# A change to a kernel

A Trainium2 kernel in raw Bass. Each change is traced through the code before it is run; then its result is given, and at the end why.

## The inputs

From the reference program:

~~~python
kernel_name = 'mk_gnn_preln_d2_gnn_r8_9fa53c'
~~~

The reference program's inputs, by name, type and shape:

~~~text
x: float32 [6250, 128]
src: int32 [206250]
dst: int32 [206250]
edge_attr_128: float32 [206250, 128]
edge_attr_4: float32 [206250, 4]
L0_gnn_t_emb: float32 [512]
L0_gnn_c1_w1: float32 [260, 128]
L0_gnn_c1_b1: float32 [128]
L0_gnn_c1_g: float32 [128]
L0_gnn_c1_bt: float32 [128]
L0_gnn_c1_w2: float32 [128, 128]
L0_gnn_c1_b2: float32 [128]
L0_gnn_c2_w1: float32 [260, 128]
L0_gnn_c2_b1: float32 [128]
L0_gnn_c2_g: float32 [128]
L0_gnn_c2_bt: float32 [128]
L0_gnn_c2_w2: float32 [128, 128]
L0_gnn_c2_b2: float32 [128]
L0_gnn_tm_w: float32 [512, 128]
L0_gnn_tm_b: float32 [128]
L0_gnn_n1_g: float32 [128]
L0_gnn_n1_b: float32 [128]
L0_gnn_n2_g: float32 [128]
L0_gnn_n2_b: float32 [128]
L0_gnn_qw: float32 [128, 128]
L0_gnn_qb: float32 [128]
L0_gnn_kw: float32 [128, 128]
L0_gnn_kb: float32 [128]
L0_gnn_vw: float32 [128, 128]
L0_gnn_vb: float32 [128]
L0_gnn_ew: float32 [4, 8]
L0_gnn_eb: float32 [8]
L0_gnn_ow: float32 [128, 128]
L0_gnn_ob: float32 [128]
L0_gnn_an_g: float32 [128]
L0_gnn_an_b: float32 [128]
L1_gnn_W_src: float32 [128, 128]
L1_gnn_W_dst: float32 [128, 128]
L1_gnn_W_edge: float32 [128, 128]
L1_gnn_attn_src: float32 [4, 32]
L1_gnn_attn_dst: float32 [4, 32]
L1_gnn_attn_edge: float32 [4, 32]
~~~

## The kernel

This version passes the check below. Parts that the changes do not touch are left out, as marked.

~~~python
import numpy as np
from contextlib import ExitStack
import concourse.bass as bass
from concourse import mybir
F32, BF16, I32 = mybir.dt.float32, mybir.dt.bfloat16, mybir.dt.int32
ALU, ACT, AX = mybir.AluOpType, mybir.ActivationFunctionType, mybir.AxisListType
ACT_ENGINE, SP_ENGINE = mybir.EngineType.Activation, mybir.EngineType.SP
P = 128
N = 6250
E = 206250
NBLK = -(-N // P)
NP = NBLK * P
NW = NP + P
GB = 7
NGRP = NBLK // GB
HALVES = ((0, 4), (4, GB))
AHEAD = 2
GS = 3
FB = 5
RANKED = ((0, 25), (25, NBLK))
GW = GB * P
QT = 4
TB = 16
BQ = TB // QT
QE, EB = QT * P, TB * P
NBATCH = -(-E // EB)
# ... lines 27 to 30 left out
RB = 3
# ... lines 32 to 34 left out
TP = TC * P
# ... lines 36 to 38 left out
H0, D0 = 8, 16
H1, D1 = 4, 32
# ... lines 41 to 59 left out
def settle(eng, passed):
    eng.sem_inc(passed, 1)
# ... lines 62 to 68 left out
def over(eng, sem, g, back=0):
    eng.wait_ge(sem, g + AHEAD + 1 - back)
class Chain:
    def __init__(self, eng, sem, base=0):
        self.eng, self.sem, self.base, self.n = eng, sem, base, 0
    def __call__(self, ins):
        self.n += 1
        ins.then_inc(self.sem, 1)
        self.eng.wait_ge(self.sem, self.base + self.n)
def bc(ap, shape):
    return ap.to_broadcast(shape)
def rsqrt(nc, link, x, y, a):
    yi, xi = y.bitcast(I32), x.bitcast(I32)
    link(nc.vector.tensor_scalar(yi, xi, 1, None, ALU.logical_shift_right))
    link(nc.vector.tensor_scalar(yi, yi, -1.0, MAGIC, ALU.mult, ALU.add))
    for _ in range(3):
# ... lines 85 to 95 stand in the diff
    link(nc.vector.tensor_tensor(hg, hg, bc(rstd.unsqueeze(2), [P, G, D0]), ALU.mult))
    link(nc.vector.tensor_tensor(h[:, :, :], h[:, :, :], bc(gamma.unsqueeze(1), [P, GB, P]), ALU.mult))
def layer_norm(nc, link, passed, out, x, parts, stats, mean, rstd, tmp):
    mean, rstd, tmp = mean[:, 0:GB], rstd[:, 0:GB], tmp[:, 0:GB]
    for b in range(GB):
        ins = nc.vector.bn_stats(parts[:, b, :], x[:, b, :])
    link(ins)
    settle(nc.vector, passed)
    for b in range(GB):
        ins = nc.vector.bn_aggr(stats[:, b, :], parts[:, b, :])
    link(ins)
    link(nc.vector.tensor_scalar(mean, stats[:, :, 1], EPS, None, ALU.add))
    rsqrt(nc, link, mean, rstd, tmp)
    for b in range(GB):
        ins = nc.vector.tensor_scalar(out[:, b, :], x[:, b, :], stats[:, b, 0:1], rstd[:, b:b + 1], ALU.subtract, ALU.mult)
    link(ins)
class Stage:
# ... lines 113 to 122 left out
    def sb(self, name, shape, dt=F32):
        return self.ctx.enter_context(self.nc.sbuf_tensor(f"{self.name}_{name}", shape, dt))
    def ps(self, name, shape):
        return self.ctx.enter_context(self.nc.psum_tensor(f"{self.name}_{name}", shape, F32))
    def sem(self, name):
        s = self.nc.alloc_semaphore(f"{self.name}_{name}")
        self.sems.append(s)
        return s
def prepare(nc, w, C, D, R):
    with Stage(nc, "prep") as st:
# ... lines 133 to 154 left out
        mean = st.sb("mean", [P, 16])
        wg = st.sb("wg", [P, 3, P])
        attn = st.sb("attn", [P, 3])
# ... lines 158 to 163 left out
        edges_loaded, loaded, stored = st.sem("edges_loaded"), st.sem("loaded"), st.sem("stored")
# ... lines 165 to 195 left out
        EDGE_LOADS, LOADS = 16 * len(edge_loads), 16 * len(loads)
        block = st.ctx.enter_context(nc.Block())
        @block.sync
        def _(sp):
            sp.wait_ge(padded, 1)
            for dst, src in edge_loads:
                sp.dma_start(dst, src).then_inc(edges_loaded, 16)
            sp.wait_ge(weights_padded, 3)
            for dst, src in loads[0::2]:
                sp.dma_start(dst, src).then_inc(loaded, 16)
            sp.wait_ge(pool_made, 1)
            for name in ("a1", "a2", "q"):
                sp.dma_start(D[name][NP:NW, :], zero[:, 0:P]).then_inc(stored, 16)
            sp.dma_start(D["ed"][NP:NW, :], zero[:, 0:NS]).then_inc(stored, 16)
            sp.wait_ge(cols_made, 1)
            sp.dma_start(D["cols"], rel_c[:, :, :]).then_inc(stored, 16)
            sp.wait_ge(places_made, 1)
            sp.dma_start(D["places"], rel_q[:, :]).then_inc(stored, 16)
            sp.wait_ge(mask_made, 1)
            sp.dma_start(D["mask"].rearrange("(q t) e -> q t e", t=TQ), mask[:, :, :]).then_inc(stored, 16)
            sp.wait_ge(stored, 16 * 7)
        @block.gpsimd
        def _(pool):
# ... lines 219 to 232 left out
            pool.affine_select(out=head[:, :], in_=head[:, :], compare_op=ALU.is_ge, fill=0.0,
                               base=0, pattern=[[-D1, H1]], channel_multiplier=1).then_inc(pool_made, 1)
            for n, (first, width) in enumerate(((0, D0), (0, D1), (H1, D1))):
                e = C["expand"][:, n, :]
                pool.affine_select(out=e, in_=e, compare_op=ALU.is_ge, fill=0.0, base=width * (MR + first),
                                   pattern=[[1, P]], channel_multiplier=-width).then_inc(pool_made, 1)
# ... lines 239 to 248 left out
            pool.affine_select(out=head[:, :], in_=head[:, :], compare_op=ALU.is_ge, fill=0.0,
                               base=D1 - 1, pattern=[[D1, H1]], channel_multiplier=-1).then_inc(pool_made, 1)
            for n, (first, width) in enumerate(((0, D0), (0, D1), (H1, D1))):
                e = C["expand"][:, n, :]
                pool.affine_select(out=e, in_=e, compare_op=ALU.is_ge, fill=0.0, base=width - 1 - width * (MR + first),
                                   pattern=[[-1, P]], channel_multiplier=width).then_inc(pool_made, 1)
# ... lines 255 to 260 left out
        def _(act):
            act.wait_ge(weights_padded, 3)
            for dst, src in loads[1::2]:
                act.dma_start(dst, src).then_inc(loaded, 16)
            act.wait_ge(loaded, LOADS)
            act.activation(temb[:, :], temb[:, :], ACT.Silu).then_inc(temb_ready, 1)
        @block.tensor
        def _(pe):
            pe.wait_ge(loaded, LOADS)
            pe.wait_ge(temb_ready, 1)
            for c in range(4):
                mm = nc.tensor.matmul(p_te[0:1, 0:P], temb[:, c:c + 1], tmw[:, c, :], start=c == 0, stop=c == 3)
            mm.then_inc(te_ready, 1)
            pe.wait_ge(te_row_made, 1)
            pe.wait_ge(pool_made, 26)
            nc.tensor.matmul(p_teb[:, 0:P], C["ones"][0:1, :], te_row[:, :], start=True, stop=True).then_inc(teb_ready, 1)
            pe.wait_ge(abd_made, 1)
            for n in range(3):
                nc.tensor.transpose(p_w[:, n * P:(n + 1) * P], wg[:, n, :], C["ident"][:, :])
                mm = nc.tensor.matmul(p_a[:, n * H1:(n + 1) * H1], wg[:, n, :], abd[:, n, :], start=True, stop=True)
            mm.then_inc(wt_ready, 1)
            pe.wait_ge(centred_made, 1)
            for n, (name, width) in enumerate((("wc1", P), ("wc2", P), ("we", H0))):
                mm = nc.tensor.matmul(p_rep[:, n * P:n * P + width], spread[:, :], C[name][:, :], start=True, stop=True)
            mm.then_inc(rep_ready, 1)
        @block.vector
        def _(dve):
            link = Chain(dve, chain)
            wide = [P, NBLK, NBATCH]
# ... lines 290 to 308 left out
            dve.sem_inc(cols_made, 1)
# ... lines 310 to 312 left out
            dve.sem_inc(places_made, 1)
# ... lines 314 to 316 left out
            dve.sem_inc(mask_made, 1)
            dve.wait_ge(loaded, LOADS)
# ... lines 319 to 321 left out
            centred = [(row(C, "ob"), P, 1), (C["wo"][:, :], P, 1)]
# ... lines 323 to 330 left out
            dve.sem_inc(centred_made, 1)
            dve.wait_ge(te_ready, 1)
            link(nc.vector.tensor_tensor(te_row[:, :], p_te[0:1, 0:P], tmb[:, :], ALU.add))
            dve.sem_inc(te_row_made, 1)
# ... lines 335 to 337 left out
            dve.sem_inc(abd_made, 1)
            dve.wait_ge(teb_ready, 1)
            link(nc.vector.tensor_copy(C["te"][:, :], p_teb[:, 0:P]))
# ... lines 341 to 352 left out
def row(C, name):
    return C["rows"][:, ROWS.index(name), :]
# ... lines 355 to 359 left out
def conv_edges(nc, l, w, C, D, acc):
    a_table, b_table = D[f"a{l}"], D[f"b{l}"]
    gamma, beta = row(C, f"c{l}_g"), row(C, f"c{l}_bt")
# ... lines 363 to 365 left out
    with Stage(nc, f"conv{l}") as st:
# ... lines 367 to 377 left out
        sq = st.sb("sq", [P, 2, QE])
        var, tmp = st.sb("var", [P, TB * H0]), st.sb("tmp", [P, TB * H0])
        rstd = st.sb("rstd", [P, RB, TB * H0])
# ... lines 381 to 390 left out
        scaled, newton = st.sem("scaled"), st.sem("newton")
# ... lines 392 to 397 left out
        block = st.ctx.enter_context(nc.Block())
        @block.sync
        def _(sp):
            def fetch_starts(b):
                sp.dma_start(starts_in[:, b.c, :], w["n0_b"][:, bass.ds(b.i * TB, TB)]).then_inc(starts_landed[b.c], 16)
            def fetch(b, nxt, _):
# ... lines 404 to 409 left out
                for dst, src in ((idx[:, b.c, :], w["src_b"][0, :, bass.ds(b.i * TB, TB)]),
# ... lines 411 to 414 left out
                    sp.dma_start(dst, src).then_inc(meta_landed[b.c], 16)
# ... lines 416 to 430 left out
        def _(pool):
            def gather(b, *_):
                pool.wait_ge(meta_landed[b.c], (b.q + 1) * META)
                for k in range(BQ):
                    done(pool, z_ready, b.quad(k) - GQ + 1)
                    settle(pool, st.passed)
                    for t in range(QT):
                        pool.indirect_dma_start(
                            gath[:, b.c * BQ + k, t, :], None, b_table,
                            bass.IndirectOffsetOnAxis(ap=idx[:, b.c, k * QT + t:k * QT + t + 1], axis=0))\
                            .then_inc(gath_landed[b.c * BQ + k], 16)
            run_batches(pool, gather)
        @block.tensor
        def _(pe):
            pe.sem_inc(z_ready, HEAD)
            pe.sem_inc(sums_ready, HEAD)
# ... lines 447 to 489 left out
        def _(act):
            for s in (sq_ready, m_ready, sums_copied, added):
                act.sem_inc(s, HEAD)
            def square(b, k):
# ... lines 494 to 496 left out
                act.activation(sq[:, s2, :], z[(b.c * BQ + k) % ZQ][:, :], ACT.Square, scale=D0 ** -0.5).then_inc(sq_ready, 1)
# ... lines 498 to 531 left out
        def _(dve):
# ... lines 533 to 584 left out
            def scale(b, k):
# ... lines 586 to 634 left out
def attention_edges(nc, gat, w, C, D, acc, first, acc_e, first_e, small, first_small):
# ... lines 636 to 640 left out
    with Stage(nc, "gat" if gat else "attn") as st:
# ... lines 642 to 695 left out
        block = st.ctx.enter_context(nc.Block())
        @block.sync
        def _(sp):
# ... lines 699 to 704 left out
            def fetch(b, nxt, _):
# ... lines 706 to 740 left out
                sp.dma_start(n0[:, b.c, :], w["n0_b"][:, bass.ds(b.i * TB, TB)]).then_inc(late_landed[b.c], 16)
                sp.dma_start(mask[:, b.c, :],
                             D["mask"][bass.ds(b.i * TB, TB), :].unsqueeze(1).to_broadcast([TB, NS, P + 1])).then_inc(late_landed[b.c], 16)
                sp.dma_start(fold_table[bass.ds(b.i * FR, FR), :], zero[:, :]).then_inc(filled, 16)
# ... lines 745 to 749 left out
        def _(pool):
            def gather(b, *_):
                pool.wait_ge(early_landed[b.c], (b.q + 1) * EARLY)
                for k in range(BQ):
                    done(pool, val_ready, b.quad(k) - GQ + 1)
                    settle(pool, st.passed)
                    for t in range(QT):
                        pool.indirect_dma_start(
                            gath[:, b.c * BQ + k, t, :], None, table,
                            bass.IndirectOffsetOnAxis(ap=idx[:, b.c, k * QT + t:k * QT + t + 1], axis=0))\
                            .then_inc(gath_landed[b.c * BQ + k], 16)
            run_batches(pool, gather)
        @block.tensor
        def _(pe):
            for s in (scored, smalls_ready, sums_ready, sums_e_ready, logitT_ready, turned):
                pe.sem_inc(s, HEAD)
# ... lines 766 to 841 left out
        def _(act):
            for s in (edge_copied, ex_ready, small_copied, sums_copied, sums_e_copied, small_freed, sums_freed, sums_e_freed):
                act.sem_inc(s, HEAD)
# ... lines 845 to 894 left out
        def _(dve):
            for s in (hotT_ready, hot_ready, logit_ready, below_ready, sm_ready, val_ready, part_ready, parts_summed,
                      val_e_ready, maxima, logit_parts):
                dve.sem_inc(s, HEAD)
            if not gat:
                nc.vector.memset(ea[:, :, :], 0.0).then_inc(zeroed, 1)
                nc.vector.tensor_tensor(wblock[:, :, :], bc(C["wrep"][:, 2 * P:2 * P + H0].unsqueeze(1), [P, TB, H0]),
                                        bc(C["own"][:, :].unsqueeze(2), [P, TB, H0]), ALU.mult).then_inc(zeroed, 1)
# ... lines 903 to 926 left out
            def logits(b):
                if gat:
# ... lines 929 to 935 left out
                    nc.vector.tensor_tensor(logit[:, :, 0:H1], mine[:, :, 0:H1], g, ALU.add).then_inc(logit_parts, 1)
# ... lines 937 to 967 left out
            def weigh(b, k):
                g, s2, s12 = b.quad(k), k % 2, b.c * BQ + k
                done(dve, smalls_ready, g - 2 + 1)
                nc.vector.tensor_tensor(hot[:, s2, :, :], bc(C["iota_row"][:, :].unsqueeze(1), [P, QT, P]),
                                        bc(cols[:, b.c, k * QT:(k + 1) * QT].unsqueeze(2), [P, QT, P]), ALU.is_equal)\
                  .then_inc(hot_ready, 1)
                done(dve, sm_ready, 2 * (b.i + 1))
                wts = sm[:, b.c, k * QT:(k + 1) * QT, :]
                heads, width, v0 = (H1, D1, 0) if gat else (H0, D0, P)
                nc.vector.tensor_tensor(val[:, s2, :, :].rearrange("p t (h d) -> p t h d", d=width),
                                        gath[:, s12, :, v0:v0 + P].rearrange("p t (h d) -> p t h d", d=width),
                                        bc(wts[:, :, 0:heads].unsqueeze(3), [P, QT, heads, width]), ALU.mult)\
                  .then_inc(val_ready, 1)
                if gat:
                    nc.vector.tensor_tensor(val_e[:, s2, :, :].rearrange("p t (h d) -> p t h d", d=D1),
                                            edge[:, s12, :, 0:P].rearrange("p t (h d) -> p t h d", d=D1),
                                            bc(wts[:, :, H1:NS].unsqueeze(3), [P, QT, H1, D1]), ALU.mult)\
                      .then_inc(val_e_ready, 1)
# ... lines 986 to 1018 left out
def fold(nc, name, w, C, table, first, first_e, first_small, soft):
    with Stage(nc, name) as st:
# ... lines 1021 to 1031 left out
        loaded, chain, ex_ready, expanded, scaled = (st.sem(n) for n in ("loaded", "chain", "ex_ready", "expanded", "scaled"))
        below_ready, shares_ready, summed, turned, rows_ready = (
            st.sem(n) for n in ("below_ready", "shares_ready", "summed", "turned", "rows_ready"))
        stored = [st.sem(f"stored{n}") for n in range(FB)]
# ... lines 1036 to 1039 left out
        block = st.ctx.enter_context(nc.Block())
        @block.sync
        def _(sp):
            sp.dma_start(n0[:, :], w["n0_p"].to_broadcast([P, TP])).then_inc(loaded, 16)
        @block.vector
        def _(dve):
# ... lines 1046 to 1048 left out
            dve.wait_ge(loaded, 16)
            link(nc.vector.memset(same[:, 0:1], 0.0))
            link(nc.vector.tensor_tensor(same[:, 1:TP], n0[:, 1:TP], n0[:, 0:TP - 1], ALU.is_equal))
            if soft:
# ... lines 1053 to 1058 left out
                for c in range(CH):
# ... lines 1060 to 1064 left out
                    dve.sem_inc(scaled, 1)
                dve.wait_ge(shares_ready, 1)
# ... lines 1067 to 1071 left out
            dve.sem_inc(summed, 1)
            for c in range(TC):
                dve.wait_ge(turned, c + 1)
                if c >= FB:
                    dve.wait_ge(stored[c % FB], c // FB * 16)
                nc.vector.tensor_copy(rows[:, c % FB, :], p_t[c % 2][:, 0:W]).then_inc(rows_ready, 1)
        @block.scalar
        def _(act):
            if soft:
                act.wait_ge(below_ready, 1)
                act.activation(below[MR:SMW, :], below[MR:SMW, :], ACT.Exp).then_inc(ex_ready, 1)
                act.wait_ge(ex_ready, 1)
                act.copy(shares[:, :], below[MR:SMW, :]).then_inc(shares_ready, 1)
        @block.tensor
        def _(pe):
            if soft:
                pe.wait_ge(ex_ready, 1)
                for c in range(CH):
                    e = slice(c * 512, min(TP, (c + 1) * 512))
                    n = e.stop - e.start
                    if c >= 2:
                        pe.wait_ge(scaled, c - 1)
                    for i, lay in enumerate(soft):
                        mm = nc.tensor.matmul(p_f[i][c % 2][:, 0:n], C["expand"][MR:SMW, lay, :], below[MR:SMW, e],
                                              start=True, stop=True)
                    mm.then_inc(expanded, 1)
            pe.wait_ge(summed, 1)
            for c in range(TC):
                e = slice(c * P, (c + 1) * P)
                if c >= 2:
                    pe.wait_ge(rows_ready, c - 1)
                for i in range(len(parts)):
                    mm = nc.tensor.transpose(p_t[c % 2][:, i * P:(i + 1) * P], folded[i][:, e], C["ident"][:, :])
                if SW:
                    mm = nc.tensor.transpose(p_t[c % 2][:, len(parts) * P:W], small[0:SW, e], C["ident"][0:SW, 0:SW])
                mm.then_inc(turned, 1)
        @block.gpsimd
        def _(pool):
            for c in range(TC):
                pool.wait_ge(rows_ready, c + 1)
                pool.indirect_dma_start(table, bass.IndirectOffsetOnAxis(ap=C["fold_row"][:, c:c + 1], axis=0),
                                        rows[:, c % FB, :], None, bounds_check=NP - 1, oob_is_err=False)\
                    .then_inc(stored[c % FB], 16)
            for n in range(FB):
                pool.wait_ge(stored[n], (TC + FB - 1 - n) // FB * 16)
def blocks_of(table, g):
    return table[bass.ds(g * GW, GW), :].rearrange("(b p) c -> p b c", p=P)
def node_stage(nc, kind, w, C, D, cnt, acc, acc_e, small, out, R=None):
    soft = kind in ("attn", "gat")
    conv = kind in ("conv1", "conv2")
    fold_table = {"first": None, "conv1": None, "conv2": None, "attn": D["fold3"], "gat": D["fold4"]}[kind]
    FW = fold_table.shape[1] if fold_table is not None else 1
    with Stage(nc, "n_" + kind) as st:
        slots = []
        for n in range(2):
            slots.append((st.sb(f"h{n}", [P, GB, P]), st.sb(f"made{n}", [P, GB, 2 * P + H1]) if kind != "gat" else None,
                          st.sb(f"made_s{n}", [P, GB, 3 * H1]), st.sb(f"cT{n}", [SMW, GW]),
                          st.sb(f"totT{n}", [P, GW]), st.sb(f"totT_e{n}", [P, GW]) if kind == "gat" else None,
                          st.sb(f"hT{n}", [P, GW]) if kind != "gat" else None, st.sb(f"sb_small{n}", [P, GB, SMW]),
                          st.sb(f"q{n}", [P, GB, P]) if kind == "conv2" else None))
        inputs = []
        for n in range(GS):
            inputs.append((st.sb(f"x{n}", [P, GB, P]), st.sb(f"fr{n}", [P, GB, FW]) if soft else None,
                           st.sb(f"more{n}", [P, GB, P]) if soft else None))
        sq, h2 = (st.sb(n, [P, GB, P]) for n in ("sq", "h2"))
# ... lines 1137 to 1142 stand in the diff
        pwb = p_w[:, 0:GB * 2 * P].rearrange("p (b f) -> p b f", f=2 * P)
        p_small = p_w if kind == "gat" else p2
        p_ws = p_w[:, GB * 2 * P:GB * (2 * P + 3 * H1)].rearrange("p (b s) -> p b s", s=3 * H1)
        loaded = [st.sem(f"loaded{n}") for n in range(GS)]
        stored = [st.sem(f"stored{n}") for n in range(2)]
        chain, copied, turned1, mapped, sums_read = (
            st.sem(n) for n in ("chain", "copied", "turned1", "mapped", "sums_read"))
        pre_act, acted, h_ready, turned2, hT_ready, tables_ready, evacuated = (
# ... lines 1151 to 1156 stand in the diff
            tile_found, ranked, degree_ready, rank_chain = (
                st.sem(n) for n in ("tile_found", "ranked", "degree_ready", "rank_chain"))
        LOADS = 16 * {"first": 1, "conv1": 0, "conv2": 1, "attn": 3, "gat": 3}[kind]
        STORES = 16 * {"first": 3, "conv1": 2, "conv2": 3, "attn": 4, "gat": 1}[kind]
        wide = [P, GB, P]
        block = st.ctx.enter_context(nc.Block())
        @block.sync
        def _(sp):
            def load(g):
                x, fr, more = inputs[g % GS]
                if kind != "conv1":
                    source = {"first": w["x"], "conv2": D["h"], "attn": w["x"], "gat": D["base"]}[kind]
                    sp.dma_start(x[:, :, :], blocks_of(source, g)).then_inc(loaded[g % GS], 16)
                if soft:
                    sp.dma_start(fr[:, :, :], blocks_of(fold_table, g)).then_inc(loaded[g % GS], 16)
                    sp.dma_start(more[:, :, :], blocks_of(D["h" if kind == "attn" else "hd"], g)).then_inc(loaded[g % GS], 16)
            def store(g, s):
                x = inputs[g % GS][0]
                h, made, made_s = slots[s][0:3]
                over(sp, evacuated, g)
                settle(sp, st.passed)
                if kind in ("first", "conv2"):
                    sp.dma_start(blocks_of(D["h"], g), x[:, :, :]).then_inc(stored[s], 16)
                if kind in ("first", "conv1"):
                    l = 1 if kind == "first" else 2
                    sp.dma_start(blocks_of(D[f"a{l}"], g), made[:, :, 0:P]).then_inc(stored[s], 16)
                    sp.dma_start(blocks_of(D[f"b{l}"], g), made[:, :, P:2 * P]).then_inc(stored[s], 16)
                elif kind == "conv2":
                    sp.dma_start(blocks_of(D["q"], g), slots[s][8][:, :, :]).then_inc(stored[s], 16)
                    sp.dma_start(blocks_of(D["kv"], g), made[:, :, 0:2 * P]).then_inc(stored[s], 16)
                elif kind == "attn":
                    sp.dma_start(blocks_of(D["g"], g), made[:, :, 0:P + H1]).then_inc(stored[s], 16)
                    sp.dma_start(blocks_of(D["base"], g), x[:, :, :]).then_inc(stored[s], 16)
                    sp.dma_start(blocks_of(D["hd"], g), made[:, :, P + H1:]).then_inc(stored[s], 16)
                    sp.dma_start(blocks_of(D["ed"], g), made_s[:, :, H1:3 * H1]).then_inc(stored[s], 16)
                else:
                    sp.dma_start(blocks_of(out, g), h[:, :, :]).then_inc(stored[s], 16)
            def step(g, s, prev, nxt):
                if prev is not None:
                    store(prev, 1 - s)
                    if g + 2 < NGRP:
                        sp.wait_ge(stored[1 - s], (prev // 2 + 1) * STORES)
# ... lines 1199 to 1204 left out
            sp.wait_ge(stored[0], (NGRP // 2 + 1) * STORES)
            sp.wait_ge(stored[1], NGRP // 2 * STORES)
        @block.tensor
        def _(pe):
            ident = C["ident"][:, :]
            for s in (turned1, mapped, turned2, tables_ready, smalls_turned):
                pe.sem_inc(s, AHEAD)
# ... lines 1212 to 1268 left out
            def tables(g, slot):
# ... lines 1270 to 1281 left out
                mm.then_inc(tables_ready, 1)
# ... lines 1283 to 1311 left out
        def _(act):
            for s in (copied, small_ready, hT_ready):
                act.sem_inc(s, AHEAD)
            if kind in ("first", "conv1", "attn"):
                act.sem_inc(evacuated, AHEAD)
# ... lines 1317 to 1336 left out
            def exponents(g):
                act.wait_ge(below_ready, g + 1)
                act.activation(fa[:, :, :], fa[:, :, :], ACT.Exp)
                act.activation(fb[:, :, :], fb[:, :, :], ACT.Exp).then_inc(ex_ready, 1)
            def turned_outputs(g, slot):
                totT = slots[slot][4]
                for n, (b0, b1) in enumerate(HALVES):
                    act.wait_ge(o_turned, g * 2 + n + 1)
                    act.copy(totT[:, b0 * P:b1 * P], p2[:, b0 * P:b1 * P]).then_inc(oT_ready, 1)
            def tables(g, s):
                made, made_s = slots[s][1:3]
                over(act, tables_ready, g)
                if g >= 2:
                    act.wait_ge(stored[s], g // 2 * STORES)
                if kind == "attn":
                    act.copy(made[:, :, 0:P], pwb[:, :, 0:P])
                    act.copy(made[:, :, P:P + H1], p_ws[:, :, 0:H1])
                    act.copy(made[:, :, P + H1:], pwb[:, :, P:2 * P])
                    act.copy(made_s[:, :, :], p_ws).then_inc(evacuated, 1)
                else:
                    act.copy(made[:, :, 0:2 * P], pwb).then_inc(evacuated, 1)
            def turned_rows(g, slot):
                hT = slots[slot][6]
                over(act, turned2, g)
                if kind == "attn":
# ... lines 1362 to 1370 stand in the diff
                    act.activation(h[:, :, :], h[:, :, :], ACT.Silu).then_inc(acted, 1)
                if soft:
# ... lines 1373 to 1378 stand in the diff
                    columns(nxt, 1 - s)
                    smalls(nxt, 1 - s)
                if kind != "gat":
                    turned_rows(g, s)
            if conv or soft:
                columns(0, 0)
# ... lines 1385 to 1390 stand in the diff
            x, fr, more = inputs[g % GS]
            sb_small = slots[s][7]
            F = FW - SMW
            sa, ma = sb_small[:, :, 0:NS], sb_small[:, :, MR:SMW]
            sf, mf = fr[:, :, F:F + NS], fr[:, :, F + MR:FW]
            over(dve, small_ready, g)
            for s_, m_, f_ in ((sa, ma, fa), (sf, mf, fb)):
                link(nc.vector.tensor_scalar(f_[:, :, :], s_, 0.0, -BIG, ALU.is_le, ALU.mult))
                link(nc.vector.tensor_tensor(f_[:, :, :], f_[:, :, :], m_, ALU.add))
            link(nc.vector.tensor_tensor(M[:, :, :], fa[:, :, :], fb[:, :, :], ALU.max))
# ... lines 1401 to 1407 stand in the diff
            link(nc.vector.tensor_tensor(S[:, :, :], S[:, :, :], M[:, :, :], ALU.add))
            link(nc.vector.tensor_scalar(S[:, :, :], S[:, :, :], 1e-6, None, ALU.max))
# ... lines 1410 to 1435 stand in the diff
                layer_norm(nc, link, st.passed, h2, x, parts, stats, mean, rstd, tmp)
                link(nc.vector.tensor_scalar(x[:, :, :], h2[:, :, :], 0.0, None, ALU.max))
                dve.sem_inc(h_ready, 1)
# ... lines 1439 to 1459 stand in the diff
            if kind == "attn":
# ... lines 1461 to 1474 stand in the diff
            if kind == "gat":
                if g >= 2:
                    dve.wait_ge(stored[s], g // 2 * STORES)
                share(link, h[:, :, :], p1b, fa, 0, H1, D1)
# ... lines 1479 to 1489 stand in the diff
            n0_rows, dst_rows, batch_i, tile_i, degree = (R[n] for n in ("n0_rows", "dst_rows", "batch_i", "tile_i", "degree"))
            def find_tiles(dve, link, part):
                b0, b1 = RANKED[part]
                bs = slice(b0, b1)
                dve.wait_ge(n0_gathered[part], (b1 - b0) * 16)
                wide = [P, b1 - b0, TB]
                link(nc.vector.tensor_tensor(below[:, bs, 0:TB], n0_rows[:, bs, :], bc(node[:, bs].unsqueeze(2), wide), ALU.is_lt))
                link(nc.vector.tensor_reduce(tile[:, 0, bs], below[:, bs, 0:TB], AX.X, ALU.add))
                link(nc.vector.scalar_tensor_tensor(tile[:, 0, bs], batch[:, bs], float(TB), tile[:, 0, bs], ALU.mult, ALU.add))
                link(nc.vector.tensor_scalar(tile[:, 0, bs], tile[:, 0, bs], -1.0, 0.0, ALU.add, ALU.max))
                link(nc.vector.tensor_copy(tile_i[:, bs], tile[:, 0, bs]))
                dve.sem_inc(tile_found, 1)
            def rank(dve, link, part):
                b0, b1 = RANKED[part]
                bs = slice(b0, b1)
                dve.wait_ge(dst_gathered[part], (b1 - b0) * 16)
                wide = [P, b1 - b0, P]
                link(nc.vector.tensor_tensor(below[:, bs, :], dst_rows[:, bs, :], bc(node[:, bs].unsqueeze(2), wide), ALU.is_lt))
                link(nc.vector.tensor_reduce(tile[:, 1, bs], below[:, bs, :], AX.X, ALU.add))
            def find_degrees(dve, link):
                dve.sem_inc(ranked, 1)
# ... lines 1511 to 1515 left out
                link(nc.vector.tensor_scalar(cnt[:, 1, :], degree[:, :], 0.0, 1.0, ALU.max, ALU.min))
            @block.gpsimd
            def _(pool):
                for part, (b0, b1) in enumerate(RANKED):
                    for b in range(b0, b1):
                        pool.indirect_dma_start(n0_rows[:, b, :], None, w["n0_b"].rearrange("o (k t) -> (o k) t", t=TB),
                                                bass.IndirectOffsetOnAxis(ap=batch_i[:, b:b + 1], axis=0))\
                            .then_inc(n0_gathered[part], 16)
                for part, (b0, b1) in enumerate(RANKED):
                    pool.wait_ge(tile_found, part + 1)
                    for b in range(b0, b1):
                        pool.indirect_dma_start(dst_rows[:, b, :], None, w["dst_r"].rearrange("o (t e) -> (o t) e", e=P),
                                                bass.IndirectOffsetOnAxis(ap=tile_i[:, b:b + 1], axis=0))\
# ... lines 1529 to 1542 stand in the diff
                assert link.n == (LINKS if prev is not None else FIRST), (kind, link.n)
            if kind != "first":
                run_groups(dve, step)
                if kind == "conv2":
                    queries_keys_values(dve, NGRP - 1, 0, Chain(dve, chain, NGRP * LINKS - (LINKS - FIRST)))
            else:
                link = Chain(dve, rank_chain)
                for g in range(NGRP):
                    step(g, g % 2, g - 1 if g else None, None)
                    if g == 1:
                        find_tiles(dve, link, 0)
                    if g == 3:
                        find_tiles(dve, link, 1)
                    if g == 5:
                        rank(dve, link, 0)
                rank(dve, link, 1)
                find_degrees(dve, link)
def build(nc, w, out):
    with ExitStack() as ctx:
        def sb(name, shape, dt=F32):
            return ctx.enter_context(nc.sbuf_tensor(name, shape, dt))
        def dram(name, shape, dt=F32):
# ... lines 1565 to 1569 left out
        for name, width in FOLDED.items():
            D[name] = dram(name, (NBATCH * FR, width))
        C = {"ident": sb("ident", [P, P]), "ones": sb("ones", [1, P]), "iota_row": sb("iota_row", [P, P], BF16),
             "iota_col": sb("iota_col", [P, 1]), "fold_row": sb("fold_row", [P, TC], I32),
             "expand": sb("expand", [P, 3, P]), "te": sb("te", [P, P]), "rows": sb("rows", [P, len(ROWS), P]),
             "wq": sb("wq", [P, P]), "wkv": sb("wkv", [P, 2, P]), "wo": sb("wo", [P, P]), "we": sb("we", [P, H0]),
             "wsd": sb("wsd", [P, 2, P]), "weta": sb("weta", [P, P + NS]), "wsa": sb("wsa", [P, 3 * H1]),
             "own": sb("own", [P, TB]), "wrep": sb("wrep", [P, 2 * P + H0])}
        for l in (1, 2):
            C[f"wab{l}"], C[f"wc{l}"], C[f"w2{l}"] = sb(f"wab{l}", [P, 2, P]), sb(f"wc{l}", [P, P]), sb(f"w2{l}", [P, P])
        cnt = sb("cnt", [P, 2, NBLK])
        with ExitStack() as ranks:
            def kept(name, shape, dt=F32):
                return ranks.enter_context(nc.sbuf_tensor(f"rank_{name}", shape, dt))
# ... lines 1584 to 1590 left out
        with nc.sbuf_tensor("acc1", [P, NW], F32) as acc:
# ... lines 1592 to 1595 left out
        with nc.sbuf_tensor("acc2", [P, NW], F32) as acc, nc.sbuf_tensor("first2", [P, TP], F32) as first, \
                nc.sbuf_tensor("small", [SMW, NW], F32) as small, nc.sbuf_tensor("first_small", [SMW, TP], F32) as first_small:
# ... lines 1598 to 1600 left out
            with nc.sbuf_tensor("acc_e", [P, NW], F32) as acc_e, nc.sbuf_tensor("first_e", [P, TP], F32) as first_e:
# ... lines 1602 to 1604 left out
def kernel(**inputs):
    import concourse.bacc as bacc
    from concourse.bass_utils import run_bass_kernel_spmd
    src, dst = np.asarray(inputs["src"]), np.asarray(inputs["dst"])
    pad = EP - E
    src = np.concatenate([src, np.zeros(pad, np.int32)])
    dst = np.concatenate([dst, np.full(pad, N, np.int32)])
# ... lines 1612 to 1638 left out
~~~

## The check

Each version is built for the chip and then run in the instruction-level simulator with its race detector on. The run must end, and the outputs must be finite and agree with the reference within bounds. A version can fail by a data race, a semaphore race, a deadlock, NaN or inf, wrong values, a read of memory that it has not written, or a refusal by the build. The simulator fills memory that was never written with NaN and refuses most reads of bytes that still belong to an earlier tile.

## Change 1, to the kernel above

~~~diff
--- before.py
+++ after.py
@@ -85,11 +85,12 @@
         link(nc.vector.tensor_tensor(a, y, y, ALU.mult))
         link(nc.vector.scalar_tensor_tensor(a, a, -0.5, x, ALU.mult, ALU.mult))
         link(nc.vector.scalar_tensor_tensor(y, a, 1.5, y, ALU.add, ALU.mult))
-def group_norm(nc, link, h, sq, mean, rstd, tmp, gamma):
+def group_norm(nc, link, h, sq, mean, rstd, tmp, gamma, dve, centred, squared, g):
     G = GW // D0
     mean, rstd, tmp = mean[:, 0:G], rstd[:, 0:G], tmp[:, 0:G]
     hg, sg = (v[:, :, :].rearrange("p b (g w) -> p (b g) w", w=D0) for v in (h, sq))
-    link(nc.vector.tensor_tensor(sq[:, :, :], h[:, :, :], h[:, :, :], ALU.mult))
+    dve.sem_inc(centred, 1)
+    dve.wait_ge(squared, g + 1)
     link(nc.vector.tensor_reduce(mean, sg, AX.X, ALU.add))
     link(nc.vector.tensor_scalar(mean, mean, 1.0 / D0, EPS, ALU.mult, ALU.add))
     rsqrt(nc, link, mean, rstd, tmp)
@@ -1137,6 +1138,8 @@
         mean, rstd, tmp = (st.sb(n, [P, GB * H0]) for n in ("mean", "rstd", "tmp"))
         parts, stats = st.sb("parts", [P, GB, 6]), st.sb("stats", [P, GB, 2])
         M, fa, fb, S = (st.sb(n, [P, GB, NS]) for n in ("M", "fa", "fb", "S"))
+        part_e = st.sb("part_e", [P, GB, P]) if kind == "gat" else None
+        qb = st.sb("qb", [P, P]) if kind == "conv2" else None
         p1, p2, p_w = st.ps("p1", [P, 1024]), st.ps("p2", [P, 1024]), st.ps("p_w", [P, 2048])
         p1b = p1[:, 0:GW].rearrange("p (b f) -> p b f", f=P)
         p2b = p2[:, 0:GW].rearrange("p (b f) -> p b f", f=P)
@@ -1151,6 +1154,11 @@
             st.sem(n) for n in ("pre_act", "acted", "h_ready", "turned2", "hT_ready", "tables_ready", "evacuated"))
         smalls_turned, small_ready, below_ready, ex_ready = (
             st.sem(n) for n in ("smalls_turned", "small_ready", "below_ready", "ex_ready"))
+        centred, squared, bias_made, bias_added, scaled = (
+            st.sem(n) for n in ("centred", "squared", "bias_made", "bias_added", "scaled"))
+        rest_added, shares_ready, parts_made, parts_added, pool_chain = (
+            st.sem(n) for n in ("rest_added", "shares_ready", "parts_made", "parts_added", "pool_chain"))
+        q_scaled, q_biased, kv_biased = (st.sem(n) for n in ("q_scaled", "q_biased", "kv_biased"))
         o_ready, o_turned, oT_ready = (st.sem(n) for n in ("o_ready", "o_turned", "oT_ready"))
         if kind == "first":
             n0_gathered, dst_gathered = ([st.sem(f"{n}{h}") for h in range(2)] for n in ("n0_gathered", "dst_gathered"))
@@ -1362,9 +1370,20 @@
                     act.activation(hT[:, :], p2[:, 0:GW], ACT.Relu).then_inc(hT_ready, 1)
                 else:
                     act.copy(hT[:, :], p2[:, 0:GW]).then_inc(hT_ready, 1)
+            def squares(g, s):
+                act.wait_ge(centred, g + 1)
+                act.activation(sq[:, :, :], slots[s][0][:, :, :], ACT.Square).then_inc(squared, 1)
+            def queries(g, s):
+                over(act, tables_ready, g)
+                if g >= 2:
+                    act.wait_ge(stored[s], g // 2 * STORES)
+                act.activation(slots[s][8][:, :, :], p2b, ACT.Identity, scale=D0 ** -0.5).then_inc(q_scaled, 1)
             def step(g, s, prev, nxt):
                 h = slots[s][0]
                 if conv:
+                    squares(g, s)
+                    if kind == "conv2" and prev is not None:
+                        queries(prev, 1 - s)
                     if nxt is not None:
                         columns(nxt, 1 - s)
                     act.wait_ge(pre_act, g + 1)
@@ -1373,6 +1392,7 @@
                     exponents(g)
                 if kind == "attn":
                     turned_outputs(g, s)
+                    squares(g, s)
                 if prev is not None and kind in ("first", "conv1", "attn"):
                     tables(prev, 1 - s)
                 if soft and nxt is not None:
@@ -1385,6 +1405,8 @@
             if soft:
                 smalls(0, 0)
             run_groups(act, step)
+            if kind == "conv2":
+                queries(NGRP - 1, 0)
             if kind in ("first", "conv1", "attn"):
                 tables(NGRP - 1, 0)
         def softmax_shares(dve, g, s, link):
@@ -1401,7 +1423,6 @@
             link(nc.vector.tensor_tensor(fa[:, :, :], fa[:, :, :], M[:, :, :], ALU.subtract))
             link(nc.vector.tensor_tensor(fb[:, :, :], fb[:, :, :], M[:, :, :], ALU.subtract))
             dve.sem_inc(below_ready, 1)
-            link(nc.vector.tensor_tensor(x[:, :, :], x[:, :, :], more[:, :, :], ALU.add))
             dve.wait_ge(ex_ready, g + 1)
             link(nc.vector.tensor_tensor(S[:, :, :], sa, fa[:, :, :], ALU.mult))
             link(nc.vector.tensor_tensor(M[:, :, :], sf, fb[:, :, :], ALU.mult))
@@ -1410,26 +1431,25 @@
             link(nc.vector.reciprocal(M[:, :, :], S[:, :, :]))
             link(nc.vector.tensor_tensor(fa[:, :, :], fa[:, :, :], M[:, :, :], ALU.mult))
             link(nc.vector.tensor_tensor(fb[:, :, :], fb[:, :, :], M[:, :, :], ALU.mult))
+            dve.sem_inc(shares_ready, 1)
         def share(link, dst, rows_, f_, s0, heads, width):
             n = dst.shape[1]
             link(nc.vector.tensor_tensor(dst.rearrange("p b (h d) -> p b h d", d=width),
                                          rows_.rearrange("p b (h d) -> p b h d", d=width),
                                          bc(f_[:, :, s0:s0 + heads].unsqueeze(3), [P, n, heads, width]), ALU.mult))
         def queries_keys_values(dve, g, s, link):
-            h, made = slots[s][8], slots[s][1]
+            made = slots[s][1]
             over(dve, tables_ready, g)
             if g >= 2:
                 dve.wait_ge(stored[s], g // 2 * STORES)
-            link(nc.vector.tensor_tensor(h[:, :, :], p2b, bc(row(C, "qb").unsqueeze(1), wide), ALU.add))
-            link(nc.vector.tensor_scalar(h[:, :, :], h[:, :, :], D0 ** -0.5, None, ALU.mult))
             link(nc.vector.tensor_tensor(made[:, :, 0:P], pwb[:, :, 0:P], bc(row(C, "kb").unsqueeze(1), wide), ALU.add))
             link(nc.vector.tensor_tensor(made[:, :, P:2 * P], pwb[:, :, P:2 * P], bc(row(C, "vb").unsqueeze(1), wide), ALU.add))
-            dve.sem_inc(evacuated, 1)
+            dve.sem_inc(kv_biased, 1)
         def vector_pass(dve, g, s, prev, link):
             x, fr, _ = inputs[g % GS]
             h = slots[s][0]
             blks = bass.ds(g * GB, GB)
-            if LOADS:
+            if LOADS and not conv:
                 dve.wait_ge(loaded[g % GS], (g // GS + 1) * LOADS)
                 settle(dve, st.passed)
             if kind == "first":
@@ -1439,21 +1459,17 @@
             if conv:
                 l = 1 if kind == "conv1" else 2
                 cg = cnt[:, :, blks]
-                link(nc.vector.tensor_tensor(h2[:, :, :], bc(row(C, f"c{l}_b2").unsqueeze(1), wide),
-                                             bc(cg[:, 1, :].unsqueeze(2), wide), ALU.mult))
                 over(dve, mapped, g)
                 link(nc.vector.tensor_tensor(h[:, :, :], p1b, bc(cg[:, 0, :].unsqueeze(2), wide), ALU.mult))
                 dve.sem_inc(sums_read, 1)
+                dve.wait_ge(bias_made, g + 1)
                 link(nc.vector.tensor_tensor(h[:, :, :], h[:, :, :], h2[:, :, :], ALU.add))
-                group_norm(nc, link, h, sq, mean, rstd, tmp, row(C, f"n{l}_g"))
+                dve.sem_inc(bias_added, 1)
+                group_norm(nc, link, h, sq, mean, rstd, tmp, row(C, f"n{l}_g"), dve, centred, squared, g)
                 link(nc.vector.tensor_tensor(h[:, :, :], h[:, :, :], bc(row(C, f"n{l}_b").unsqueeze(1), wide), ALU.add))
                 dve.sem_inc(pre_act, 1)
                 if kind == "conv2" and prev is not None:
                     queries_keys_values(dve, prev, 1 - s, link)
-                dve.wait_ge(acted, g + 1)
-                other = bc(C["te"][:, :].unsqueeze(1), wide) if kind == "conv1" else x[:, :, :]
-                link(nc.vector.tensor_tensor(x[:, :, :], h[:, :, :], other, ALU.add))
-                dve.sem_inc(h_ready, 1)
             if soft:
                 softmax_shares(dve, g, s, link)
                 over(dve, turned1, g)
@@ -1461,14 +1477,14 @@
                 for b0, b1 in HALVES:
                     bs = slice(b0, b1)
                     share(link, h[:, bs, :], p1b[:, bs, :], fa[:, bs, :], 0, H0, D0)
-                    share(link, sq[:, bs, :], fr[:, bs, 0:P], fb[:, bs, :], 0, H0, D0)
-                    link(nc.vector.tensor_tensor(h[:, bs, :], h[:, bs, :], sq[:, bs, :], ALU.add))
+                    dve.wait_ge(parts_made, 2 * g + (b0 > 0) + 1)
+                    link(nc.vector.tensor_tensor(h[:, bs, :], h[:, bs, :], fr[:, bs, 0:P], ALU.add))
                     dve.sem_inc(o_ready, 1)
-                link(nc.vector.tensor_tensor(x[:, :, :], x[:, :, :], bc(row(C, "an_b").unsqueeze(1), wide), ALU.add))
                 over(dve, mapped, g)
                 link(nc.vector.tensor_tensor(h[:, :, :], p1b, bc(row(C, "ob").unsqueeze(1), wide), ALU.add))
                 dve.sem_inc(sums_read, 1)
-                group_norm(nc, link, h, sq, mean, rstd, tmp, row(C, "an_g"))
+                group_norm(nc, link, h, sq, mean, rstd, tmp, row(C, "an_g"), dve, centred, squared, g)
+                dve.wait_ge(rest_added, g + 1)
                 link(nc.vector.tensor_tensor(x[:, :, :], x[:, :, :], h[:, :, :], ALU.add))
                 layer_norm(nc, link, st.passed, h2, x, parts, stats, mean, rstd, tmp)
                 dve.sem_inc(h_ready, 1)
@@ -1479,11 +1495,8 @@
                 share(link, h2[:, :, :], p2b, fa, H1, H1, D1)
                 dve.sem_inc(sums_read, 1)
                 link(nc.vector.tensor_tensor(h[:, :, :], h[:, :, :], h2[:, :, :], ALU.add))
+                dve.wait_ge(parts_made, g + 1)
                 link(nc.vector.tensor_tensor(h[:, :, :], h[:, :, :], x[:, :, :], ALU.add))
-                share(link, sq[:, :, :], fr[:, :, 0:P], fb, 0, H1, D1)
-                link(nc.vector.tensor_tensor(h[:, :, :], h[:, :, :], sq[:, :, :], ALU.add))
-                share(link, sq[:, :, :], fr[:, :, P:2 * P], fb, H1, H1, D1)
-                link(nc.vector.tensor_tensor(h[:, :, :], h[:, :, :], sq[:, :, :], ALU.add))
                 dve.sem_inc(evacuated, 1)
         if kind == "first":
             node, below, batch, tile = (R[n] for n in ("node", "below", "batch", "tile"))
@@ -1529,14 +1542,83 @@
                             .then_inc(dst_gathered[part], 16)
                 for part, (b0, b1) in enumerate(RANKED):
                     pool.wait_ge(dst_gathered[part], (b1 - b0) * 16)
+        if kind != "first":
+            @block.gpsimd
+            def _(pool):
+                link = Chain(pool, pool_chain)
+                if kind == "conv2":
+                    pool.sem_inc(evacuated, AHEAD)
+                def before_silu(g):
+                    l = 1 if kind == "conv1" else 2
+                    cg = cnt[:, :, bass.ds(g * GB, GB)]
+                    if g:
+                        pool.wait_ge(bias_added, g)
+                    nc.gpsimd.tensor_tensor(h2[:, :, :], bc(row(C, f"c{l}_b2").unsqueeze(1), wide),
+                                            bc(cg[:, 1, :].unsqueeze(2), wide), ALU.mult).then_inc(bias_made, 1)
+                def behind_silu(g, s):
+                    x, h = inputs[g % GS][0], slots[s][0]
+                    if LOADS:
+                        pool.wait_ge(loaded[g % GS], (g // GS + 1) * LOADS)
+                    pool.wait_ge(acted, g + 1)
+                    other = bc(C["te"][:, :].unsqueeze(1), wide) if kind == "conv1" else x[:, :, :]
+                    nc.gpsimd.tensor_tensor(x[:, :, :], h[:, :, :], other, ALU.add).then_inc(h_ready, 1)
+                def query_bias(g, s):
+                    q = slots[s][8]
+                    pool.wait_ge(q_scaled, g + 1)
+                    nc.gpsimd.tensor_tensor(q[:, :, :], q[:, :, :], bc(qb[:, :].unsqueeze(1), wide), ALU.add).then_inc(q_biased, 1)
+                    pool.wait_ge(q_biased, g + 1)
+                    pool.wait_ge(kv_biased, g + 1)
+                    pool.sem_inc(evacuated, 1)
+                def weigh(dst, rows_, s0, heads, width):
+                    n = dst.shape[1]
+                    return nc.gpsimd.tensor_tensor(dst.rearrange("p b (h d) -> p b h d", d=width),
+                                                   rows_.rearrange("p b (h d) -> p b h d", d=width),
+                                                   bc(s0.unsqueeze(3), [P, n, heads, width]), ALU.mult)
+                def rest(g):
+                    x, fr, more = inputs[g % GS]
+                    pool.wait_ge(loaded[g % GS], (g // GS + 1) * LOADS)
+                    link(nc.gpsimd.tensor_tensor(x[:, :, :], x[:, :, :], more[:, :, :], ALU.add))
+                    if kind == "attn":
+                        link(nc.gpsimd.tensor_tensor(x[:, :, :], x[:, :, :], bc(row(C, "an_b").unsqueeze(1), wide), ALU.add))
+                        pool.sem_inc(rest_added, 1)
+                def fold_parts(g):
+                    x, fr, _ = inputs[g % GS]
+                    pool.wait_ge(shares_ready, g + 1)
+                    if kind == "attn":
+                        for b0, b1 in HALVES:
+                            weigh(fr[:, b0:b1, 0:P], fr[:, b0:b1, 0:P], fb[:, b0:b1, 0:H0], H0, D0).then_inc(parts_made, 1)
+                    else:
+                        for n in range(2):
+                            link(weigh(part_e[:, :, :], fr[:, :, n * P:(n + 1) * P], fb[:, :, n * H1:(n + 1) * H1], H1, D1))
+                            link(nc.gpsimd.tensor_tensor(x[:, :, :], x[:, :, :], part_e[:, :, :], ALU.add))
+                        pool.sem_inc(parts_made, 1)
+                if kind == "conv2":
+                    link(nc.gpsimd.tensor_scalar(qb[:, :], row(C, "qb"), D0 ** -0.5, None, ALU.mult))
+                if conv:
+                    before_silu(0)
+                if soft:
+                    rest(0)
+                for g in range(NGRP):
+                    if conv:
+                        if g + 1 < NGRP:
+                            before_silu(g + 1)
+                        if kind == "conv2" and g:
+                            query_bias(g - 1, (g - 1) % 2)
+                        behind_silu(g, g % 2)
+                    if soft:
+                        fold_parts(g)
+                        if g + 1 < NGRP:
+                            rest(g + 1)
+                if kind == "conv2":
+                    query_bias(NGRP - 1, 0)
         @block.vector
         def _(dve):
             dve.sem_inc(sums_read, AHEAD)
             dve.sem_inc(h_ready, AHEAD)
-            if kind in ("conv2", "gat"):
+            if kind == "gat":
                 dve.sem_inc(evacuated, AHEAD)
-            LINKS = {"first": 16, "conv1": 21, "conv2": 25, "attn": 55, "gat": 23}[kind]
-            FIRST = LINKS - (4 if kind == "conv2" else 0)
+            LINKS = {"first": 16, "conv1": 18, "conv2": 20, "attn": 50, "gat": 18}[kind]
+            FIRST = LINKS - (2 if kind == "conv2" else 0)
             def step(g, s, prev, _):
                 link = Chain(dve, chain, g * LINKS - (LINKS - FIRST) if prev is not None else 0)
                 vector_pass(dve, g, s, prev, link)
~~~

### Trace

1. The hunks, in order.
   - `group_norm` loses its squaring link and gains `centred`/`squared`.
   - New SBUF: `part_e` (gat), `qb` (conv2). Thirteen semaphores are new.
   - Act gains `squares` and `queries`, placed in `step`, plus a final `queries(NGRP - 1, 0)`.
   - `softmax_shares` loses `x + more` and gains `shares_ready`.
   - `queries_keys_values` loses the q part and ends in `kv_biased`.
   - `vector_pass`: conv no longer waits `loaded`, makes `h2` or adds into `x`. The soft kinds take parts from `fr`/`x` behind `parts_made` and `rest_added`.
   - A new Pool block serves all kinds but "first". The `evacuated` head start and the LINKS counts change.

2. Link counts, against the assertion. conv1 loses the `h2` product, the square and the `x` add: 21-3=18. conv2 loses those and two q links: 25-5=20, and a first step omits only k and v, so FIRST=18. attn loses `x+more`, two `sq` shares, `an_b` and the square: 55-5=50. gat loses `x+more` and four: 23-5=18. The last conv2 base is 7*20-2=138, which equals 18+6*20. All agree.

3. `squares`. DVE finishes `h` through a link, then `dve.sem_inc(centred, 1)`. Act at g=0 waits 1, at g=3 waits 4, at g=6 waits 7, reads `slots[s][0]`, writes `sq`, and increments `squared`. DVE waits the same number before reducing `sg`. Can Act overwrite `sq` for g+1 while DVE reads g? `centred` g+2 comes behind DVE's linked reads of g. The `sq` writes of attn's shares are gone, so no third party remains.

4. Does `squares(g)` ahead of Act's other work make a cycle? In conv it needs DVE's `mapped` g, fed by `columns(g)` in Act's step g-1 or the opening `columns(0, 0)`. The bias comes from Pool: the wait in `before_silu(g)` itself is only for `bias_added` g from the preceding group, and what Pool issues ahead of it belongs to earlier groups. In attn, `squares(g)` follows `turned_outputs(g)`, which supplies the input to the map. `tables(prev)` now comes later, but its `p_w` evacuation is needed by the following table write. No printed line makes a cycle.

5. `queries(prev)` now precedes `columns(nxt)` in conv2. It waits `tables_ready`, needing `hT` of prev, made at the end of Act's previous step, and `h_ready` of prev from Pool's previous trip. Would PE want `columns(nxt)` before it issues tables of prev? The PE step is left out. Attn on the same stage already runs `tables(prev)` before `columns(nxt)` on Act, so that order is served at least for attn. The conv2 order rests on an unseen line.

6. conv2 q path. Act writes q after `stored[s]` reaches `g // 2 * STORES`: none for g=0,1; 48 for g=2,3; 144 for g=6. The next stores into that slot need `evacuated`, which Pool gives only after `q_biased` and `kv_biased`, so no later increment can meet the wait. The value is p2*s + qb*s, equal to (p2+qb)*s. `qb` is written through a waited link before its first read. Act reads `p2` (banks 2-3) and DVE reads `p_w` (banks 4-7): disjoint. GpSimd touches no PSUM, as the Trainium skill's PSUM page requires.

7. `h2` in conv. Pool writes group 0 and sets `bias_made`=1. DVE waits 1, adds with a link, and sets `bias_added`=1. Pool writes group 1 after that. At g=6 there is no further write. Both directions are ordered.

8. `x` and `h` in `behind_silu`. Pool waits `loaded` for conv2, then `acted` g+1, and writes `x`. DVE no longer waits `acted`, so may it write `h` slot s at g+2 while Pool still reads group g? DVE waits `mapped` g+2, which needs `columns(g+2)` from Act's step g+1. That follows `turned_rows(g)`, which waits `turned2` of g, behind `h_ready` of g, given by Pool's own add. The chain covers it, as far as the left-out PE lines take their plain roles. The SP store of `x` follows `evacuated`, behind the same `h_ready`.

9. `h_ready` has increments of 2 from DVE and 1 per group from Pool. Pool's first follows `acted`, hence `pre_act`, hence DVE's head start in program order. A wait for 3 needs both. `evacuated` in conv2 is Pool's alone; for gat it is DVE's alone.

10. Pool order in conv2 at g: `before_silu(g+1)`, `query_bias(g-1)`, `behind_silu(g)`. The middle one waits `q_scaled` and `kv_biased` at g, which depend on tables of g-1 and DVE's `pre_act` of g. Neither needs `behind_silu(g)`. It runs.

11. attn parts. Pool scales `fr[:, :, 0:P]` in place by `fb[:, :, 0:H0]` after `shares_ready`. DVE waits 1 and 2 at g=0, 7 and 8 at g=3, 13 and 14 at g=6. DVE's own reads of `fr` before those waits are the columns from F on, linked earlier. DVE rewrites `fb` at g+1 only after both waits. Two Pool weighs without a wait between them touch disjoint blocks, so the GPSIMD page's warning about one core reading another's output does not bite.

12. gat parts. `rest(g)` links `x + more`. Two rounds write `part_e` and add it to `x`, each linked, then `parts_made`. The head offsets 0 and H1 match the removed shares. The slot's reload needs stores of that group, behind `evacuated` and these waits; for attn, behind `h_ready` and `rest_added`. SP's `step` is partly left out, but `stored[1 - s]` is waited for prev. The `loaded` waits stay tied to one load in the same way.

13. Space in gat grows by 7*128*4=3584 bytes. The stage is large beside `acc`, `acc_e` and `small` (25600 bytes each), and TC, SMW and ROWS are left out, so the total cannot be formed. A refusal stays possible without a line that shows it.

14. Weighing. No fault appears in the printed lines. The riskiest new access is DVE's reuse of `h` without `acted`, closed by `mapped` behind `turned2` and `h_ready`. What remains is the unseen PE order for `queries` and the gat space. The forecast is a pass.

Verdict before the run: it passes the check (chance of passing: 85 in 100).

### Result

The version passed the check. It also gave the right result on a Trainium2 chip.

## Why change 1 passed

A near version failed with a semaphore race:

~~~text
SemaphoreRace: SP (I-130523) waits for semaphore $117 n_conv2_evacuated >= 3, which can be met by DVE (I-130976) (incremented it to 2), Pool (I-130933) (incremented it to 3) and also by DVE (I-130976) (incremented it to 2), DVE (I-131068) (incremented it to 4): on hardware the wait may pass after either.
~~~

From that version to this one (the hunks that bear on the fault; 2 others are left out):

~~~diff
--- before.py
+++ after.py
@@ -1159,5 +1159,5 @@
         rest_added, shares_ready, parts_made, parts_added, pool_chain = (
             st.sem(n) for n in ("rest_added", "shares_ready", "parts_made", "parts_added", "pool_chain"))
-        q_scaled = st.sem("q_scaled")
+        q_scaled, q_biased, kv_biased = (st.sem(n) for n in ("q_scaled", "q_biased", "kv_biased"))
         o_ready, o_turned, oT_ready = (st.sem(n) for n in ("o_ready", "o_turned", "oT_ready"))
         if kind == "first":
@@ -1445,5 +1445,5 @@
             link(nc.vector.tensor_tensor(made[:, :, 0:P], pwb[:, :, 0:P], bc(row(C, "kb").unsqueeze(1), wide), ALU.add))
             link(nc.vector.tensor_tensor(made[:, :, P:2 * P], pwb[:, :, P:2 * P], bc(row(C, "vb").unsqueeze(1), wide), ALU.add))
-            dve.sem_inc(evacuated, 1)
+            dve.sem_inc(kv_biased, 1)
         def vector_pass(dve, g, s, prev, link):
             x, fr, _ = inputs[g % GS]
@@ -1547,4 +1547,6 @@
             def _(pool):
                 link = Chain(pool, pool_chain)
+                if kind == "conv2":
+                    pool.sem_inc(evacuated, AHEAD)
                 def before_silu(g):
                     l = 1 if kind == "conv1" else 2
@@ -1564,5 +1566,8 @@
                     q = slots[s][8]
                     pool.wait_ge(q_scaled, g + 1)
-                    nc.gpsimd.tensor_tensor(q[:, :, :], q[:, :, :], bc(qb[:, :].unsqueeze(1), wide), ALU.add).then_inc(evacuated, 1)
+                    nc.gpsimd.tensor_tensor(q[:, :, :], q[:, :, :], bc(qb[:, :].unsqueeze(1), wide), ALU.add).then_inc(q_biased, 1)
+                    pool.wait_ge(q_biased, g + 1)
+                    pool.wait_ge(kv_biased, g + 1)
+                    pool.sem_inc(evacuated, 1)
                 def weigh(dst, rows_, s0, heads, width):
                     n = dst.shape[1]
@@ -1611,5 +1616,5 @@
             dve.sem_inc(sums_read, AHEAD)
             dve.sem_inc(h_ready, AHEAD)
-            if kind in ("conv2", "gat"):
+            if kind == "gat":
                 dve.sem_inc(evacuated, AHEAD)
             LINKS = {"first": 16, "conv1": 18, "conv2": 20, "attn": 50, "gat": 18}[kind]
~~~

The place most likely to break was `evacuated` in conv2, because two engines now empty one group: Act and Pool make q, DVE makes k and v. SP's store waits through `over(sp, evacuated, g)`, which is 3 for g=0.

The near version gave the head start on DVE, then one increment from DVE and one from Pool for each group. The message names exactly this: `n_conv2_evacuated >= 3` after DVE's 2 can be met by Pool (to 3), or by another DVE increment. Either may pass while the other half is unfinished.

Here every conv2 increment of `evacuated` is Pool's: `pool.sem_inc(evacuated, AHEAD)`, then one per group, in program order. DVE counts `kv_biased` instead. Before the increment stand `pool.wait_ge(q_biased, g + 1)` and `pool.wait_ge(kv_biased, g + 1)`; the first waits out the q add's own completion, the second DVE's linked k and v writes. So 3 has one source and means all of group 0 is made.

The deciding rule, one unambiguous set of increments for each wait, comes from the message. Two hunks of the near diff are left out; the printed ones alone remove the two-source count that the message names.

The trace in hindsight. The forecast was right. Step 9 decided it, with step 6: `evacuated` in conv2 is Pool's alone and follows both `q_biased` and `kv_biased`. Recounted: 13 new semaphores, links 18, 20, 50 and 18, last conv2 base 138, `stored` values 48 and 144, `part_e` 3584 bytes.

Step 5 (PE's order against `queries`), step 8 (PE's waits between `h_ready` and `turned2`), step 12 (SP's reloads) and step 13 (the gat space) rested partly on left-out lines. The result settles steps 5 and 13: the run ended, and the build found room. It also reports no race at the `h` and `x` reuse of steps 8 and 12; the chip gave the right result.

To carry over. When a change splits the work behind one completion semaphore between two engines, check that the increments each wait counts, the head start included, cover both halves, and that every increment it does not count is ordered after the wait or after the counted ones. One engine that makes them all, each only after waiting for both halves on separate semaphores, is a simple way to get this.
